# A change to a kernel

A Trainium2 kernel in Tile for eight cores. Each change is traced through the code before it is run; then its result is given, and at the end why.

## The inputs

From the reference program:

~~~python
kernel_name = 'mk_prb_d1_jaxref_r8_5d4ddb'
_drawn_inputs = setup_float32
def setup_float32(seed: int=0):
    np.random.seed(seed)
    _w = jnp.asarray
    def _L0_attn_setup():
        import jax, jax.numpy as jnp
        import numpy as np
        B, S, D = (2, 256, 128)
        H, DH = (16, 64)
        SCALE = DH ** (-0.5)
        key = jax.random.key(0)
        ks = jax.random.split(key, 5)
        def w(k, shape):
            return jax.random.normal(k, shape, dtype=jnp.float32) * 0.02
        return {'x': jax.random.normal(ks[0], (B, S, D), dtype=jnp.float32), 'Wq': w(ks[1], (D, H * DH)), 'Wk': w(ks[2], (D, H * DH)), 'Wv': w(ks[3], (D, H * DH)), 'Wo': w(ks[4], (H * DH, D)), 'bo': jnp.zeros((D,), dtype=jnp.float32)}
    _L0_attn_in = _L0_attn_setup()
    def _L0_ffn_setup():
        import jax, jax.numpy as jnp
        import numpy as np
        B, T, D, E = (4, 128, 128, 8)
        HD = 4 * D
        key = jax.random.key(0)
        k1, k2, k3, k4 = jax.random.split(key, 4)
        std = 0.5 * D ** (-0.5)
        bound = 3.0 ** 0.5 * std
        x = jax.random.normal(k1, (B, T, D), dtype=jnp.float32)
        router_w = jax.random.normal(k2, (E, D), dtype=jnp.float32) * 0.02
        expert_fc = jax.random.uniform(k3, (E, D, HD), dtype=jnp.float32, minval=-bound, maxval=bound)
        expert_proj = jax.random.normal(k4, (E, D, HD), dtype=jnp.float32) * 0.02
        return {'x': x, 'router_w': router_w, 'expert_fc': expert_fc, 'expert_proj': expert_proj}
    _L0_ffn_in = _L0_ffn_setup()
    _d = {'L0_attn_x': _L0_attn_in['x'], 'L0_attn_Wq': _L0_attn_in['Wq'], 'L0_attn_Wk': _L0_attn_in['Wk'], 'L0_attn_Wv': _L0_attn_in['Wv'], 'L0_attn_Wo': _L0_attn_in['Wo'], 'L0_attn_bo': _L0_attn_in['bo'], 'L0_ffn_router_w': _L0_ffn_in['router_w'], 'L0_ffn_expert_fc': _L0_ffn_in['expert_fc'], 'L0_ffn_expert_proj': _L0_ffn_in['expert_proj']}
    _x0 = _d['L0_attn_x']
    _d['L0_attn_x'] = jax.random.normal(jax.random.fold_in(jax.random.key(0), 1), (1, 2048, 128), dtype=_x0.dtype)
    del _x0
    return _d
def setup_float32(seed=0):
    import zlib
    import numpy as np
    out = dict(_drawn_inputs(seed))
    spreads = {'L0_attn_bo': (0.0, 0.316)}
    factors = {'L0_attn_Wq': 8.0, 'L0_attn_Wk': 8.0, 'L0_attn_Wv': 8.0, 'L0_attn_Wo': 8.0}
    for name, (base, spread) in spreads.items():
        noise = np.random.default_rng([zlib.crc32(name.encode()), seed]).standard_normal(out[name].shape)
        drawn = base * np.exp(spread * noise) if base else spread * noise
        out[name] = jnp.asarray(drawn.astype(out[name].dtype))
    for name, factor in factors.items():
        out[name] = (out[name] * factor).astype(out[name].dtype)
    return out
def setup_inputs():
    return {k: jnp.asarray(v).astype(jnp.bfloat16) for k, v in setup_float32(0).items()}
~~~

## The kernel

This version passes the check below.

~~~python
import concourse.bass as bass
from concourse import mybir
from concourse.masks import make_identity
BF = mybir.dt.bfloat16
F32 = mybir.dt.float32
ALU = mybir.AluOpType
ACTF = mybir.ActivationFunctionType
AX = mybir.AxisListType
ENG = mybir.EngineType
CORES = ("core_a", "core_b", "hbm")
GROUP = [list(range(8))]
def input_shard_spec():
    return {
        "L0_attn_x": (None, CORES, None),
        "L0_attn_Wq": (None, CORES),
        "L0_attn_Wk": (None, CORES),
        "L0_attn_Wv": (None, CORES),
        "L0_ffn_expert_proj": (CORES, None, None),
    }
def sync_dep(tc, later, earlier, why):
    tc.add_manual_dep(later.ins, earlier.ins.name,
                      mybir.DependencyInfo(mybir.DependencyClass.Sync, mybir.DependencyReason.DATA), reason=why)
def kernel(tc, ins, outs):
    nc = tc.nc
    out = outs[0]
    x, wq, wk, wv = (ins["L0_attn_" + n] for n in ("x", "Wq", "Wk", "Wv"))
    wo, bo = ins["L0_attn_Wo"], ins["L0_attn_bo"]
    rw, fc, proj = (ins["L0_ffn_" + n] for n in ("router_w", "expert_fc", "expert_proj"))
    with tc.sbuf_pool(name="const", bufs=1) as cp, tc.sbuf_pool(name="work", bufs=2) as wp, \
            tc.sbuf_pool(name="pp", bufs=9) as pp, \
            tc.psum_pool(name="ps", bufs=2) as ps, tc.psum_pool(name="pb", bufs=2) as pb, tc.psum_pool(name="pa", bufs=1) as pa, \
            tc.manual_schedule(engines={ENG.PE, ENG.Activation, ENG.DVE}):
        def C(shape, dt, name):
            return cp.tile(shape, dt, name=name)
        def S():
            return ps.tile([128, 2, 512], F32, name="S", tag="S")
        def B(dt=F32):
            return pb.tile([128, 512 if dt == F32 else 1024], dt, name="B", tag="B")
        def gather(dst, src):
            with tc.collective(replica_groups=GROUP, shared_outs=[dst], sems=1) as cc:
                inc = cc.remote_dma_broadcast_einops(dst, src, remote_sem=cc.sems[0], repeat="R p f -> S p R f")
                cc.wait_inc(cc.sems[0], inc, acquire=[dst])
        def alltoall(dst, src):
            with tc.collective(replica_groups=GROUP, shared_outs=[dst], sems=1) as cc:
                inc = cc.remote_dma_broadcast_einops(dst, src, remote_sem=cc.sems[0], rearrange="R p S f -> S p R f")
                cc.wait_inc(cc.sems[0], inc, acquire=[dst])
        xt = [C([128, 128], BF, f"xt{t}") for t in range(2)]
        wk_s, wq_s, wv_s = C([128, 128], BF, "wk_s"), C([128, 128], BF, "wq_s"), C([128, 128], BF, "wv_s")
        nc.sync.dma_start(out=xt[0][:], in_=x[0, 0:128])
        nc.gpsimd.dma_start(out=wk_s[:], in_=wk[:, :])
        nc.sync.dma_start(out=xt[1][:], in_=x[0, 128:256])
        nc.sync.dma_start(out=wq_s[:], in_=wq[:, :])
        nc.sync.dma_start(out=wv_s[:], in_=wv[:, :])
        rw_s = C([8, 128], BF, "rw_s")
        nc.sync.dma_start(out=rw_s[:], in_=rw[:, :])
        pj_s = C([128, 512], BF, "pj_s")
        nc.sync.dma_start(out=pj_s[:], in_=proj[0])
        eps = C([128, 1], F32, "eps")
        nc.vector.memset(eps[:], 1e-5)
        warm = wp.tile([128, 1], F32, name="warm")
        nc.scalar.activation(warm[:], eps[:], ACTF.Sqrt)
        ident = C([128, 128], BF, "ident")
        make_identity(nc, ident[:])
        identf = C([8, 8], F32, "identf")
        make_identity(nc, identf[:])
        iota8 = C([128, 8], F32, "iota8")
        nc.gpsimd.iota(iota8[:], pattern=[[1, 8]], base=0, channel_multiplier=0,
                       allow_small_or_imprecise_dtypes=True)
        v1 = C([128, 16, 2, 65], BF, "v1")
        nc.gpsimd.memset(v1[:, :, :, 64:65], 1.0)
        xall = [C([128, 8, 128], BF, f"xall{t}") for t in range(2)]
        pjt = C([128, 8, 512], BF, "pjt")
        kT = C([128, 2048], BF, "kT")
        qT = C([128, 8, 256], BF, "qT")
        otr = [C([128, 8, 128], BF, f"otr{t}") for t in range(2)]
        yall = [C([128, 8, 128], BF, f"yall{t}") for t in range(2)]
        accf = C([128, 2, 128], F32, "accf")
        mask = C([128, 2, 8], F32, "mask")
        xown = C([128, 2, 128], BF, "xown")
        mvs, sds, xtp, evac = [], [], [], []
        for t in range(2):
            st = wp.tile([128, 6], F32, name="st")
            mv = wp.tile([128, 2], F32, name="mv")
            nc.vector.bn_stats(out=st[:], in_=xt[t][:])
            nc.vector.bn_aggr(out=mv[:], in_=st[:])
            sd = wp.tile([128, 1], F32, name="sd")
            nc.scalar.activation(sd[:], mv[:, 1:2], ACTF.Sqrt, bias=eps[:])
            sds.append(sd)
            mvs.append(mv)
        for t in range(2):
            rstd = wp.tile([128, 1], F32, name="rstd")
            nc.vector.reciprocal(rstd[:], sds[t][:])
            xn = wp.tile([128, 128], BF, name="xn")
            nc.vector.tensor_scalar(out=xn[:], in0=xt[t][:], scalar1=mvs[t][:, 0:1], scalar2=rstd[:],
                                    op0=ALU.subtract, op1=ALU.mult)
            xtp.append(B(BF))
            nc.tensor.transpose(xtp[t][:, 0:128], xn[:], ident[:])
        xrp = ps.tile([128, 2, 1024], BF, name="xrp", tag="S")
        for t in range(2):
            nc.tensor.transpose(xrp[:, 0, t * 128:(t + 1) * 128], xt[t][:], ident[:])
        for t in range(2):
            evac.append(nc.vector.tensor_copy(xown[:, t], xtp[t][:, 0:128]))
        nc.scalar.activation(warm[:], eps[:], ACTF.Exp)
        rsum = wp.tile([8, 1], F32, name="rsum")
        nc.vector.tensor_reduce(out=rsum[:], in_=rw_s[:], axis=AX.X, op=ALU.add)
        nc.vector.tensor_scalar_mul(rsum[:], rsum[:], 1.0 / 128)
        rwc = wp.tile([8, 128], F32, name="rwc")
        nc.vector.tensor_scalar(out=rwc[:], in0=rw_s[:], scalar1=rsum[:], scalar2=None, op0=ALU.subtract)
        bo_b = C([128, 128], BF, "bo_b")
        wo_s = C([128, 8, 128], BF, "wo_s")
        fc_s = [C([128, 2, 512], BF, f"fc_s{i}") for i in range(4)]
        late = [nc.sync.dma_start(out=fc_s[i][:], in_=fc[2 * i:2 * i + 2].rearrange("e d h -> d e h")) for i in range(4)]
        late.append(nc.sync.dma_start(out=bo_b[:], in_=bo[:].unsqueeze(0).broadcast_to([128, 128])))
        late.append(nc.sync.dma_start(out=wo_s[:], in_=wo.rearrange("(r p) d -> p r d", p=128)))
        for d in late:
            sync_dep(tc, d, evac[1], "the exchange of the tokens goes first on the DMA engines")
        pjp = ps.tile([128, 2, 1024], BF, name="pjp", tag="S")
        for c in range(4):
            nc.tensor.transpose(pjp[:, 0, c * 128:(c + 1) * 128], pj_s[:, c * 128:(c + 1) * 128], ident[:])
        pjo = C([128, 512], BF, "pjo")
        nc.vector.tensor_copy(pjo[:], pjp[:, 0, 0:512])
        parts = [(xall[0][:], xown[:, 0]), (xall[1][:], xown[:, 1]), (pjt[:], pjo[:])]
        with tc.collective(replica_groups=GROUP, shared_outs=[d for d, _ in parts], sems=3) as cc:
            for (dst, src), sem in zip(parts, cc.sems):
                cc.remote_dma_broadcast_einops(dst, src, remote_sem=sem, repeat="R p f -> S p R f")
            for (dst, src), sem in zip(parts, cc.sems):
                cc.wait_inc(sem, 16, acquire=[dst])
        rp = B()
        nc.tensor.transpose(rp[:, 0:8], rwc[:], identf[:])
        xraw = C([128, 256], F32, "xraw")
        nc.vector.tensor_copy(xraw[:], xrp[:, 0, 0:256])
        rwT = C([128, 8], F32, "rwT")
        nc.vector.tensor_copy(rwT[:], rp[:, 0:8])
        lgs = C([128, 2, 8], F32, "lgs")
        def routing_mm():
            lg = B()
            for t in range(2):
                nc.tensor.matmul(lg[:, t * 8:t * 8 + 8], lhsT=xraw[:, t * 128:(t + 1) * 128], rhs=rwT[:], start=True, stop=True)
            nc.vector.tensor_copy(lgs[:].rearrange("p t e -> p (t e)"), lg[:, 0:16])
        def routing():
            mx8 = wp.tile([128, 2, 8], F32, name="mx8")
            ix8 = wp.tile([128, 2, 8], mybir.dt.uint32, name="ix8")
            ixf = wp.tile([128, 2], F32, name="ixf")
            for t in range(2):
                nc.vector.max(out=mx8[:, t], in_=lgs[:, t])
                nc.vector.max_index(out=ix8[:, t], in_max=mx8[:, t], in_values=lgs[:, t])
            nc.vector.tensor_copy(ixf[:], ix8[:, :, 0])
            for t in range(2):
                nc.vector.tensor_scalar(out=mask[:, t], in0=iota8[:], scalar1=ixf[:, t:t + 1], scalar2=None,
                                        op0=ALU.is_equal)
            for t in range(2):
                nc.vector.tensor_tensor(accf[:, t], xt[t][:], bo_b[:], op=ALU.add)
        acc = [pa.tile([128, 512], F32, name=f"acc{i}") for i in range(2)]
        def q_mm(dst, j):
            nc.tensor.matmul(dst, lhsT=wq_s[:], rhs=xall[j // 4][:, :, 32 * (j % 4):32 * (j % 4) + 32],
                             start=True, stop=True, skip_group_check=True)
        def q_one(j):
            s = B()
            q_mm(s[:, 0:256], j)
            nc.vector.tensor_copy(qT[:, j], s[:, 0:256])
        def k_mm(dst, k0, nk):
            t, r = k0 // 8, k0 % 8
            nc.tensor.matmul(dst, lhsT=wk_s[:], rhs=xall[t][:, r:r + nk].rearrange("p r f -> p (r f)"),
                             start=True, stop=True, skip_group_check=True)
        def k_copy(src, k0, nk):
            nc.vector.tensor_copy(kT[:, k0 * 128:(k0 + nk) * 128], src)
        def k_four(s, k0):
            k_mm(s[:], k0, 4)
            k_copy(s[:], k0, 4)
        def v_four(s, k0):
            for i in range(4):
                k = k0 + i
                nc.tensor.matmul(s[:, i * 128:(i + 1) * 128], lhsT=xall[k // 8][:, k % 8], rhs=wv_s[:],
                                 start=(i == 0), stop=True, skip_group_check=True)
            nc.vector.tensor_copy(v1[:, k0:k0 + 4, :, 0:64], s[:].rearrange("p (k h d) -> p k h d", k=4, h=2))
        sS, pS, accs = {}, {}, {}
        def QK(n):
            j, kk = n // 8, n % 8
            s = sS[n] = S()
            for i in range(2):
                k = kk * 2 + i
                for h in range(2):
                    hs = slice(64 * h, 64 * h + 64)
                    nc.tensor.matmul(s[:, h, i * 256:(i + 1) * 256], lhsT=kT[hs, k * 128:(k + 1) * 128],
                                     rhs=qT[hs, j], start=(i == 0), stop=True, skip_group_check=True)
        def EXP(n):
            p = pS[n] = pp.tile([128, 2, 512], BF, name="p")
            nc.scalar.activation(p[:], sS.pop(n)[:], ACTF.Exp, scale=0.125)
        def PV(n):
            j, kk = n // 8, n % 8
            p = pS.pop(n)
            for i in range(2):
                k = kk * 2 + i
                for h in range(2):
                    for u in range(2):
                        c = (h * 2 + u) * 65
                        for rb in ((None,) if j == 7 else (0, 1)):
                            rs = slice(0, 128) if rb is None else slice(64 * rb, 64 * rb + 64)
                            nc.tensor.matmul(acc[rb or 0][:, c:c + 65],
                                             lhsT=p[rs, h, i * 256 + u * 128:i * 256 + (u + 1) * 128],
                                             rhs=v1[rs, k, h, :],
                                             start=(k == 0 and h == 0 and u == 0), stop=(k == 15),
                                             skip_group_check=True)
        ons = {}
        def normalise(j):
            on = ons[j] = wp.tile([128, 2, 2, 64], BF, name="on")
            rl = wp.tile([128, 4, 1], F32, name="rl")
            if j == 7:
                src = acc[0][:, 0:260].rearrange("p (a b) -> p a b", b=65)
            else:
                half = wp.tile([128, 260], F32, name="half")
                nc.vector.tensor_copy(half[:], acc[0][:, 0:260])
                osum = wp.tile([128, 4, 65], F32, name="osum")
                nc.vector.tensor_tensor(osum[:].rearrange("p a b -> p (a b)"), acc[1][:, 0:260], half[:], op=ALU.add)
                src = osum[:]
            nc.vector.reciprocal(rl[:], src[:, :, 64:65])
            for us in ([slice(0, 1), slice(1, 2)] if j == 7 else [slice(0, 2)]):
                nu = us.stop - us.start
                nc.vector.tensor_tensor(on[:, us].rearrange("p u h d -> p h u d"),
                                        src[:, :, 0:64].rearrange("p (h u) d -> p h u d", h=2)[:, :, us],
                                        rl[:].rearrange("p (h u) o -> p h u o", h=2)[:, :, us].broadcast_to([128, 2, nu, 64]),
                                        op=ALU.mult)
        hqs, hrs = {}, {}
        def expert_h(e, b):
            s = B()
            for c in range(2):
                nc.tensor.matmul(s[:, c * 256:(c + 1) * 256],
                                 lhsT=fc_s[e // 2][:, e % 2, (2 * b + c) * 128:(2 * b + c + 1) * 128],
                                 rhs=xown[:].rearrange("p t f -> p (t f)"), start=(c == 0), stop=True, skip_group_check=True)
            hr = wp.tile([128, 512], BF, name="hr")
            nc.vector.tensor_scalar_max(hr[:], s[:], 0.0)
            if b == 0:
                hqs[e] = wp.tile([128, 4, 256], BF, name="hq")
            nc.gpsimd.tensor_tensor(hqs[e][:, 2 * b:2 * b + 2].rearrange("p c f -> p (c f)"), hr[:], hr[:], op=ALU.mult)
        def expert_o(e):
            s = B()
            hq = hqs.pop(e)
            for t in range(2):
                for c in range(4):
                    nc.tensor.matmul(s[:, t * 128:(t + 1) * 128], lhsT=hq[:, c, t * 128:(t + 1) * 128],
                                     rhs=pjt[:, e, c * 128:(c + 1) * 128], start=(t == 0 and c == 0), stop=(c == 3),
                                     skip_group_check=True)
            for t in range(2):
                nc.vector.scalar_tensor_tensor(out=accf[:, t], in0=s[:, t * 128:(t + 1) * 128],
                                               scalar=mask[:, t, e:e + 1], in1=accf[:, t], op0=ALU.mult, op1=ALU.add)
        def send(j):
            on = ons.pop(j)
            ot = wp.tile([128, 8, 32], BF, name="ot")
            s = B()
            if j == 7:
                s2 = B()
                for u, d in enumerate((s, s2)):
                    nc.tensor.matmul(d[:, 0:128], lhsT=on[:, u].rearrange("p h d -> p (h d)"), rhs=ident[:], start=True, stop=True)
                nc.vector.tensor_copy(ot[:, 0:4].rearrange("p r f -> p (r f)"), s[:, 0:128])
                nc.scalar.copy(ot[:, 4:8].rearrange("p r f -> p (r f)"), s2[:, 0:128])
            else:
                for u in range(2):
                    nc.tensor.matmul(s[:, u * 128:(u + 1) * 128], lhsT=on[:, u].rearrange("p h d -> p (h d)"),
                                     rhs=ident[:], start=(u == 0), stop=True, skip_group_check=True)
                nc.vector.tensor_copy(ot[:].rearrange("p r f -> p (r f)"), s[:, 0:256])
            alltoall(otr[j // 4][:, :, 32 * (j % 4):32 * (j % 4) + 32], ot[:])
        def output(t, lo, hi):
            s = B()
            for r in range(8):
                nc.tensor.matmul(s[0:hi, 0:128], lhsT=otr[t][:, r, 0:hi], rhs=wo_s[:, r], start=(r == 0), stop=(r == 7))
            y = wp.tile([128, 128], BF, name="y")
            nc.vector.tensor_tensor(y[lo:hi], s[lo:hi, 0:128], accf[lo:hi, t], op=ALU.add)
            gather(yall[t][lo:hi], y[lo:hi])
            nc.sync.dma_start(out=out[0].rearrange("(r t p) d -> t p r d", t=2, p=128)[t, lo:hi], in_=yall[t][lo:hi])
        s = B()
        q_mm(s[:, 0:256], 0)
        s1 = B()
        k_mm(s1[:, 0:256], 0, 2)
        nc.scalar.copy(qT[:, 0], s[:, 0:256])
        k_copy(s1[:, 0:256], 0, 2)
        k_mm(acc[0][:], 2, 4)
        k_mm(acc[1][:, 0:256], 6, 2)
        QK(0)
        k_copy(acc[0][:, 0:256], 2, 2)
        QK(1)
        k_copy(acc[0][:, 256:512], 4, 2)
        k_copy(acc[1][:, 0:256], 6, 2)
        events = {}
        def at(n, f, *a):
            events.setdefault(n, []).append(lambda: f(*a))
        at(0, lambda: k_four(B(), 8))
        at(0, routing_mm)
        at(1, lambda: k_four(B(), 12))
        at(1, lambda: v_four(acc[0], 0))
        at(2, lambda: v_four(acc[1], 4))
        at(2, lambda: v_four(B(), 8))
        at(3, lambda: v_four(B(), 12))
        at(4, q_one, 1)
        at(5, routing)
        for j in range(8):
            at(8 * j + 8, normalise, j)
            at(8 * j + 11, send, j) if j < 7 else at(8 * j + 8, send, j)
            if j >= 2:
                at(8 * (j - 2) + 11, q_one, j)
        for e, n in enumerate((9, 13, 17, 25, 29, 33, 41, 45)):
            at(n, expert_h, e, 0)
            at(n, expert_h, e, 1)
        for e, n in enumerate((15, 21, 23, 31, 37, 39, 47, 49)):
            at(n, expert_o, e)
        at(53, output, 0, 0, 128)
        at(61, output, 1, 0, 96)
        pv_at = {0: 4, 1: 4, 2: 5, 3: 5, 4: 6, 5: 6, 6: 7, 7: 8}
        for j in range(1, 8):
            pv_at[8 * j] = 8 * j + 2
        for n in range(64 + 1):
            if 0 < n and n + 1 < 64:
                QK(n + 1)
            if n < 64:
                EXP(n)
            for i in range(64):
                if pv_at.get(i, i + 1) == n:
                    PV(i)
            for ev in events.get(n, ()):
                ev()
        output(1, 96, 128)
~~~

## The check

Each version is built for the chip and then run in the instruction-level simulator with its race detector on. The run must end, and the outputs must be finite and agree with the reference within bounds. A version can fail by a data race, a semaphore race, a deadlock, NaN or inf, wrong values, a read of memory that it has not written, or a refusal by the build. The simulator fills memory that was never written with NaN and refuses most reads of bytes that still belong to an earlier tile. Tile gives a tile its slot at its first write; tiles of one tag take their slots in the order in which the code first writes them, while other ready work may be reordered; a deadlock over slots is found when the kernel is built.

## Change 1, to the kernel above

~~~diff
--- before.py
+++ after.py
@@ -59,6 +59,13 @@
         nc.vector.memset(eps[:], 1e-5)
         warm = wp.tile([128, 1], F32, name="warm")
         nc.scalar.activation(warm[:], eps[:], ACTF.Sqrt)
+        acc = [pa.tile([128, 512], F32, name=f"acc{i}") for i in range(2)]
+        zero = C([128, 512], BF, "zero")
+        nc.vector.memset(zero[:], 0.0)
+        def spin(n, w=512):
+            for _ in range(n):
+                nc.tensor.matmul(acc[1][:, 0:w], lhsT=zero[:, 0:128], rhs=zero[:, 0:w], start=True, stop=True)
+        spin(7)
         ident = C([128, 128], BF, "ident")
         make_identity(nc, ident[:])
         identf = C([8, 8], F32, "identf")
@@ -75,6 +82,8 @@
         otr = [C([128, 8, 128], BF, f"otr{t}") for t in range(2)]
         yall = [C([128, 8, 128], BF, f"yall{t}") for t in range(2)]
         accf = C([128, 2, 128], F32, "accf")
+        og = [C([128, 8, 128], BF, f"og{u}") for u in range(2)]
+        rest = C([128, 8, 64], BF, "rest")
         mask = C([128, 2, 8], F32, "mask")
         xown = C([128, 2, 128], BF, "xown")
         mvs, sds, xtp, evac = [], [], [], []
@@ -125,12 +134,12 @@
                 cc.remote_dma_broadcast_einops(dst, src, remote_sem=sem, repeat="R p f -> S p R f")
             for (dst, src), sem in zip(parts, cc.sems):
                 cc.wait_inc(sem, 16, acquire=[dst])
-        rp = B()
-        nc.tensor.transpose(rp[:, 0:8], rwc[:], identf[:])
+        nc.tensor.transpose(acc[0][:, 0:8], rwc[:], identf[:])
+        spin(3)
         xraw = C([128, 256], F32, "xraw")
         nc.vector.tensor_copy(xraw[:], xrp[:, 0, 0:256])
         rwT = C([128, 8], F32, "rwT")
-        nc.vector.tensor_copy(rwT[:], rp[:, 0:8])
+        nc.vector.tensor_copy(rwT[:], acc[0][:, 0:8])
         lgs = C([128, 2, 8], F32, "lgs")
         def routing_mm():
             lg = B()
@@ -150,7 +159,6 @@
                                         op0=ALU.is_equal)
             for t in range(2):
                 nc.vector.tensor_tensor(accf[:, t], xt[t][:], bo_b[:], op=ALU.add)
-        acc = [pa.tile([128, 512], F32, name=f"acc{i}") for i in range(2)]
         def q_mm(dst, j):
             nc.tensor.matmul(dst, lhsT=wq_s[:], rhs=xall[j // 4][:, :, 32 * (j % 4):32 * (j % 4) + 32],
                              start=True, stop=True, skip_group_check=True)
@@ -177,26 +185,35 @@
         def QK(n):
             j, kk = n // 8, n % 8
             s = sS[n] = S()
-            for i in range(2):
-                k = kk * 2 + i
+            ni, q0, nq = (2, 0, 256) if j < 7 else (4, 128 * (kk // 4), 128)
+            for i in range(ni):
+                k = (kk * 2 + i) if j < 7 else (kk % 4) * 4 + i
                 for h in range(2):
                     hs = slice(64 * h, 64 * h + 64)
-                    nc.tensor.matmul(s[:, h, i * 256:(i + 1) * 256], lhsT=kT[hs, k * 128:(k + 1) * 128],
-                                     rhs=qT[hs, j], start=(i == 0), stop=True, skip_group_check=True)
+                    nc.tensor.matmul(s[:, h, i * nq:(i + 1) * nq], lhsT=kT[hs, k * 128:(k + 1) * 128],
+                                     rhs=qT[hs, j, q0:q0 + nq], start=(i == 0), stop=True, skip_group_check=True)
         def EXP(n):
             p = pS[n] = pp.tile([128, 2, 512], BF, name="p")
             nc.scalar.activation(p[:], sS.pop(n)[:], ACTF.Exp, scale=0.125)
         def PV(n):
             j, kk = n // 8, n % 8
             p = pS.pop(n)
+            if j == 7:
+                for i in range(4):
+                    k = (kk % 4) * 4 + i
+                    for h in range(2):
+                        nc.tensor.matmul(acc[kk // 4][:, h * 65:h * 65 + 65], lhsT=p[:, h, i * 128:(i + 1) * 128],
+                                         rhs=v1[:, k, h, :], start=(k == 0 and h == 0), stop=(k == 15),
+                                         skip_group_check=True)
+                return
             for i in range(2):
                 k = kk * 2 + i
                 for h in range(2):
                     for u in range(2):
                         c = (h * 2 + u) * 65
-                        for rb in ((None,) if j == 7 else (0, 1)):
-                            rs = slice(0, 128) if rb is None else slice(64 * rb, 64 * rb + 64)
-                            nc.tensor.matmul(acc[rb or 0][:, c:c + 65],
+                        for rb in range(2):
+                            rs = slice(64 * rb, 64 * rb + 64)
+                            nc.tensor.matmul(acc[rb][:, c:c + 65],
                                              lhsT=p[rs, h, i * 256 + u * 128:i * 256 + (u + 1) * 128],
                                              rhs=v1[rs, k, h, :],
                                              start=(k == 0 and h == 0 and u == 0), stop=(k == 15),
@@ -205,21 +222,48 @@
         def normalise(j):
             on = ons[j] = wp.tile([128, 2, 2, 64], BF, name="on")
             rl = wp.tile([128, 4, 1], F32, name="rl")
-            if j == 7:
-                src = acc[0][:, 0:260].rearrange("p (a b) -> p a b", b=65)
-            else:
-                half = wp.tile([128, 260], F32, name="half")
-                nc.vector.tensor_copy(half[:], acc[0][:, 0:260])
-                osum = wp.tile([128, 4, 65], F32, name="osum")
-                nc.vector.tensor_tensor(osum[:].rearrange("p a b -> p (a b)"), acc[1][:, 0:260], half[:], op=ALU.add)
-                src = osum[:]
+            half = wp.tile([128, 260], F32, name="half")
+            nc.vector.tensor_copy(half[:], acc[0][:, 0:260])
+            osum = wp.tile([128, 4, 65], F32, name="osum")
+            nc.vector.tensor_tensor(osum[:].rearrange("p a b -> p (a b)"), acc[1][:, 0:260], half[:], op=ALU.add)
+            nc.vector.reciprocal(rl[:], osum[:, :, 64:65])
+            nc.vector.tensor_tensor(on[:].rearrange("p u h d -> p h u d"),
+                                    osum[:, :, 0:64].rearrange("p (h u) d -> p h u d", h=2),
+                                    rl[:].rearrange("p (h u) o -> p h u o", h=2).broadcast_to([128, 2, 2, 64]),
+                                    op=ALU.mult)
+        def normalise_last(u):
+            on = ons[u] = wp.tile([128, 2, 64], BF, name="on7")
+            rl = wp.tile([128, 2, 1], F32, name="rl7")
+            src = acc[u][:, 0:130].rearrange("p (h d) -> p h d", d=65)
             nc.vector.reciprocal(rl[:], src[:, :, 64:65])
-            for us in ([slice(0, 1), slice(1, 2)] if j == 7 else [slice(0, 2)]):
-                nu = us.stop - us.start
-                nc.vector.tensor_tensor(on[:, us].rearrange("p u h d -> p h u d"),
-                                        src[:, :, 0:64].rearrange("p (h u) d -> p h u d", h=2)[:, :, us],
-                                        rl[:].rearrange("p (h u) o -> p h u o", h=2)[:, :, us].broadcast_to([128, 2, nu, 64]),
-                                        op=ALU.mult)
+            nc.vector.tensor_tensor(on[:], src[:, :, 0:64], rl[:].broadcast_to([128, 2, 64]), op=ALU.mult)
+        def send_last(u):
+            s = B()
+            nc.tensor.matmul(s[:, 0:128], lhsT=ons.pop(u)[:].rearrange("p h d -> p (h d)"), rhs=ident[:], start=True, stop=True)
+            ot = wp.tile([128, 128], BF, name="ot7")
+            nc.vector.tensor_copy(ot[:], s[:, 0:128])
+            gather(og[u][:], ot[:])
+        def residual():
+            hl = wp.tile([128, 2, 128], BF, name="hl")
+            nc.vector.tensor_copy(hl[:, 0], accf[:, 1])
+            nc.vector.tensor_tensor(hl[:, 1], accf[:, 1], hl[:, 0], op=ALU.subtract)
+            s = B()
+            for i in range(2):
+                nc.tensor.matmul(s[:, 32 * i:32 * i + 32], lhsT=hl[:, i], rhs=ident[:, 96:128], start=(i == 0), stop=True,
+                                 skip_group_check=True)
+            rt = wp.tile([128, 64], BF, name="rt")
+            nc.vector.tensor_copy(rt[:], s[:, 0:64])
+            gather(rest[:], rt[:])
+        def output_last(u):
+            s = B()
+            for i in range(2):
+                nc.tensor.matmul(s[:, 0:128], lhsT=rest[:, 4 * u:4 * u + 4, 32 * i:32 * i + 32], rhs=ident[:],
+                                 start=(i == 0), stop=False)
+            for r in range(8):
+                nc.tensor.matmul(s[:, 0:128], lhsT=og[u][:, r], rhs=wo_s[:, r], start=False, stop=(r == 7))
+            y = wp.tile([128, 128], BF, name="y7")
+            nc.vector.tensor_copy(y[:], s[:, 0:128])
+            nc.sync.dma_start(out=out[0].rearrange("(r t p) d -> r t p d", t=2, p=128)[4 * u:4 * u + 4, 1, 96:128], in_=y[:])
         hqs, hrs = {}, {}
         def expert_h(e, b):
             s = B()
@@ -247,17 +291,10 @@
             on = ons.pop(j)
             ot = wp.tile([128, 8, 32], BF, name="ot")
             s = B()
-            if j == 7:
-                s2 = B()
-                for u, d in enumerate((s, s2)):
-                    nc.tensor.matmul(d[:, 0:128], lhsT=on[:, u].rearrange("p h d -> p (h d)"), rhs=ident[:], start=True, stop=True)
-                nc.vector.tensor_copy(ot[:, 0:4].rearrange("p r f -> p (r f)"), s[:, 0:128])
-                nc.scalar.copy(ot[:, 4:8].rearrange("p r f -> p (r f)"), s2[:, 0:128])
-            else:
-                for u in range(2):
-                    nc.tensor.matmul(s[:, u * 128:(u + 1) * 128], lhsT=on[:, u].rearrange("p h d -> p (h d)"),
-                                     rhs=ident[:], start=(u == 0), stop=True, skip_group_check=True)
-                nc.vector.tensor_copy(ot[:].rearrange("p r f -> p (r f)"), s[:, 0:256])
+            for u in range(2):
+                nc.tensor.matmul(s[:, u * 128:(u + 1) * 128], lhsT=on[:, u].rearrange("p h d -> p (h d)"),
+                                 rhs=ident[:], start=(u == 0), stop=True, skip_group_check=True)
+            nc.vector.tensor_copy(ot[:].rearrange("p r f -> p (r f)"), s[:, 0:256])
             alltoall(otr[j // 4][:, :, 32 * (j % 4):32 * (j % 4) + 32], ot[:])
         def output(t, lo, hi):
             s = B()
@@ -292,17 +329,20 @@
         at(3, lambda: v_four(B(), 12))
         at(4, q_one, 1)
         at(5, routing)
-        for j in range(8):
+        for j in range(7):
             at(8 * j + 8, normalise, j)
-            at(8 * j + 11, send, j) if j < 7 else at(8 * j + 8, send, j)
-            if j >= 2:
-                at(8 * (j - 2) + 11, q_one, j)
+            at(8 * j + 11, send, j)
+        for j in range(2, 8):
+            at(8 * ((j - 2) // 2) + 11, q_one, j)
         for e, n in enumerate((9, 13, 17, 25, 29, 33, 41, 45)):
             at(n, expert_h, e, 0)
             at(n, expert_h, e, 1)
         for e, n in enumerate((15, 21, 23, 31, 37, 39, 47, 49)):
             at(n, expert_o, e)
+        at(51, residual)
         at(53, output, 0, 0, 128)
+        at(60, normalise_last, 0)
+        at(61, send_last, 0)
         at(61, output, 1, 0, 96)
         pv_at = {0: 4, 1: 4, 2: 5, 3: 5, 4: 6, 5: 6, 6: 7, 7: 8}
         for j in range(1, 8):
@@ -317,4 +357,7 @@
                     PV(i)
             for ev in events.get(n, ()):
                 ev()
-        output(1, 96, 128)
+        normalise_last(1)
+        send_last(1)
+        output_last(0)
+        output_last(1)
~~~

### Trace

1. The diff, hunk by hunk.
- Setup: `acc` (two PSUM banks, pool `pa`) is created early, `zero` [128,512] BF is added, and `spin(7)` issues matmuls into `acc[1]`.
- New const tiles: `og[0..1]` [128,8,128] BF and `rest` [128,8,64] BF.
- Router transpose: it moves from a `B` tile to `acc[0][:, 0:8]`, followed by `spin(3)`. `rwT` is copied from `acc[0]`. The late `acc` creation goes.
- `QK`/`PV`: for j == 7 the work splits by query half, with 4 key blocks of 128 queries per step and `acc[kk // 4]` as target.
- `normalise` loses its j == 7 branch. `normalise_last`, `send_last`, `residual` and `output_last` are new, with tags `on7`, `rl7`, `ot7`, `hl`, `rt`, `y7`.
- `send` loses its j == 7 branch.
- Schedule: `q_one` moves earlier, j = 7 leaves the loop, `residual` runs at 51, `normalise_last(0)` at 60 and `send_last(0)` at 61. The tail is replaced.

2. `spin`: `nc.tensor.matmul(acc[1][:, 0:w], lhsT=zero[:, 0:128], rhs=zero[:, 0:w], start=True, stop=True)`. `zero` is fully written by `nc.vector.memset(zero[:], 0.0)` just before. The output is 512 fp32, one bank. Does a zero reach a result? The next writer is `k_mm(acc[1][:, 0:256], 6, 2)` with `start=True`, and only columns 0:256 are copied out. Later, `v_four(acc[1], 4)` starts with i == 0, which clears the bank's bits. Nothing reads the spin output.

3. `acc[0][:, 0:8]`: the fp32 transpose of `rwc` [8,128] gives [128,8] fp32, and `identf` is [8,8]. The reader is `nc.vector.tensor_copy(rwT[:], acc[0][:, 0:8])`. The next writer of that bank is `k_mm(acc[0][:], 2, 4)`, later in program order, so Tile makes PE wait for the DVE copy. DVE reaches that copy after `xraw`, which needs only the older `xrp`. No cycle forms, and one B slot use disappears.

4. `QK` for j = 7. n = 56: kk = 0, q0 = 0, nq = 128, k = 0..3, columns i*128 up to 512. n = 59: k = 12..15. n = 60: kk = 4, q0 = 128, k = 0..3. n = 63: k = 12..15. Each h owns its own bank of S. i = 0 starts and clears that bank, and i = 1..3 then find clear bits and overwrite. All 1024 columns that `EXP` reads are written. The two h values use different row halves but different banks, so the row-tile collision does not arise.

5. `PV` for j = 7: `lhsT=p[:, h, i * 128:(i + 1) * 128]` matches that layout. `start=(k == 0 and h == 0)` fires at n = 56 for `acc[0]` and at n = 60 for `acc[1]`. h = 1 at columns 65:130 finds bits just cleared and overwrites, then accumulates through k = 15. As the Trainium skill's PSUM page says, `first_mm` clears bits over the whole bank, so two open groups may share it when the first matmul issued alone carries the flag, on disjoint columns. That is the case here.

6. Is `acc` overwritten too early? `pv_at[56]` = 58, PV(57) is also at 58, PV(58) at 59, PV(59) at 60. `normalise(6)` is at 56, after PV(55) in the same trip, and reads both banks before PV(56). `normalise_last(0)` at 60 comes after PV(59). PV(60) at 61 writes only `acc[1]`. PV(63) at n = 64 precedes `normalise_last(1)`. Every order matches the data.

7. `ons` keys: `normalise_last` uses 0 and 1. `send(0)` popped key 0 at 11 and `send(1)` popped key 1 at 19, so no key is reused while live. `send(6)` at 59 pops 6.

8. Hoisted `q_one`: j = 2,3 at 11, j = 4,5 at 19, j = 6,7 at 27. First needs: QK(16) is issued at n = 15, QK(24) at 23, QK(56) at 55. All are earlier than their use. Each takes a B tile, fills it and evacuates it, so the two slots rotate without a held tile.

9. `send_last(u)`: `on7` is [128 queries, 128 hd], and the identity matmul gives [hd, query]. `gather` puts rank r's copy in `og[u][:, r]`. `wo_s[:, r]` holds Wo rows r*128.., which are rank r's two heads. Summing eight products yields [query, d], and the query order is (rank 4u..4u+3, 32 tokens), since `q_mm` reads `xall[1][:, :, 96:128]`.

10. `residual` at 51: the last `expert_o` is at 49, so `accf[:, 1]` is final. `hl[:, 0]` is the bf16 part and `hl[:, 1]` the remainder. `rhs=ident[:, 96:128]` selects tokens 96..127, giving [d, 32] each. i = 0 clears the bank and i = 1 writes other columns. `rt` [128,64] is gathered into `rest` [128,8,64].

11. `output_last`: `rest[:, 4 * u:4 * u + 4, 32 * i:32 * i + 32]` is 128 columns in (rank, token) order. Against `ident` it gives [query, d], starting the group at i = 0. The `og` products all have `start=False` and the last stops, on the same 128 columns. Is a strided stationary operand legal? Its partitions come from dim 0, and the later dims step inside the row. `rhs` already uses such a pattern; the builder's rule for `lhsT` is not printed.

12. The final DMA: `out` is [4, 32, 128] and `in_=y[:]` is [128, 128]. Both hold 16384 elements in the same (r p) d order, and the SBUF side steps partitions only in dim 0. Whether the builder wants equal shapes is not printed. The rows t = 1, 96:128 are disjoint from `output(1, 0, 96)`, and u = 0,1 cover ranks 0-3 and 4-7. Every row of `out` is written.

13. The removed j = 7 `send` fed `otr[1][:, :, 96:128]`. The only remaining reader is `otr[t][:, r, 0:hi]` with hi = 96, columns filled by sends 4..6. The last of these is at 59, before 61.

14. Collectives: each dst (`og[0]`, `og[1]`, `rest`) is used once, read after `acquire=[dst]`, and all cores issue in the same order. Sources `ot7` (two uses, two slots) and `rt` (one use) are never rewritten.

15. Slots at the tail: `send_last(1)` and `output_last(0)` take the B slots. `output_last(1)` reuses `send_last(1)`'s, freed by a DVE copy already issued. PSUM stays at 4 + 2 + 2 = 8 banks. SBUF growth is under 10 KiB on a kernel far below the limit. `normalise_last` has one PSUM input per DVE instruction.

16. No ordering or value fault was found. The riskiest new accesses are the reuse of `acc` by halves, closed by `pv_at` and `start=(k == 0 and h == 0)`, and the mismatched shapes of the last DMA, closed only in element order and count. The forecast is a pass, with a build refusal as the residual risk.

Verdict before the run: it passes the check (chance of passing: 82 in 100).

### Result

The version was refused by the build.

~~~text
AssertionError: matmul: the stationary operand (lhsT) lowers to [[512, 128], [64, 4], [1, 32]], which must be a [K, M] pattern with exactly one free dimension (got 3 dims including the partition dim); slice or rearrange lhsT so its free dims merge (the compiler back end: "RHS AP can only have one free dimension")
~~~

## Trying a fix

The build refuses a stationary operand with two free dimensions. The message's [[512, 128], [64, 4], [1, 32]] is `rest[:, 4 * u:4 * u + 4, 32 * i:32 * i + 32]` in `output_last`, a line of the change: `rest` has 8 * 64 = 512 elements per partition, four rank rows stand 64 apart, and 32 of each row's 64 columns are taken. Since 64 is not 32, the rows cannot merge. Step 11 left this rule open. The other `lhsT` slices have one free run or merge, as `hl[:, i]`, `og[u][:, r]` and the `(h d)` views do. The repair can lay each part's 4 * 32 = 128 columns side by side. Splitting the gather would also do, but a local DVE copy keeps the exchange and its counts as they are.

~~~diff
--- before.py
+++ after.py
@@ -256,7 +256,10 @@
             gather(rest[:], rt[:])
         def output_last(u):
+            rq = wp.tile([128, 2, 128], BF, name="rq")
+            nc.vector.tensor_copy(rq[:].rearrange("p i (r f) -> p r i f", f=32),
+                                  rest[:, 4 * u:4 * u + 4].rearrange("p r (i f) -> p r i f", i=2))
             s = B()
             for i in range(2):
-                nc.tensor.matmul(s[:, 0:128], lhsT=rest[:, 4 * u:4 * u + 4, 32 * i:32 * i + 32], rhs=ident[:],
+                nc.tensor.matmul(s[:, 0:128], lhsT=rq[:, i], rhs=ident[:],
                                  start=(i == 0), stop=False)
             for r in range(8):
~~~

`rq[:, i]` is 128 adjacent columns in (rank, token) order, so the operand has one free dimension. Both sides of the copy are [128, 4, 2, 32], and the read waits for the acquired `rest`. Tag `rq` is used twice on two slots and adds 1 KiB per partition. No B slot is held across the wait. The refused matmul came before the last DMA, whose [4, 32, 128] against [128, 128] shapes may be refused next; that is the main risk. Chance of passing: 66 in 100.

The patched version passed the check.

The run confirms that both `lhsT=rq[:, i]` and the feared last DMA, [4, 32, 128] against [128, 128], are accepted, and that values agree; the patched version was not run on a chip. The patch cures the fault and keeps the whole change. It gives up feeding `rest` straight to TensorE: each `output_last` now waits for a DVE copy. The layout of `rest` at the gather was the other place to mend.

## Why change 1 failed

The rule comes from the build's message: a stationary operand may have one free dimension after merging, and two merge only when the outer step equals the inner count times the inner step. Before the change, each `lhsT` was either one run or adjacent runs, as in `on[:, u].rearrange("p h d -> p (h d)")`, so the rule was never tested.

On a chip. The build refuses this version, so no program exists and nothing reaches a chip.

The trace in hindsight. Step 11 met the line and asked "Is a strided stationary operand legal?". It leaned on "`rhs` already uses such a pattern", but that is `q_mm`'s moving operand, `xall[j // 4][:, :, 32 * (j % 4):32 * (j % 4) + 32]`, which says nothing about the stationary one. It then left the rule as not printed, and step 16 omitted it, naming the shapes of the last DMA instead.

The printed code gave a strong hint. Every `lhsT` of the passing kernel reduces to one free dim. Among its matmul inputs, a pattern whose two free dims do not merge stands only in `rhs`. Working out the steps would have shown that this new operand alone does not merge.

Step 12's doubt about the three-dim `out` slice against `in_=y[:]` was unfounded: the patched version keeps that DMA unchanged and passed.

To carry over. When a change slices any tensor as `lhsT`, write out the step and count of each free dim and check that they merge into one; a two-dim pattern accepted as `rhs` is no evidence for the stationary operand.
